# A change to a kernel

A Trainium2 kernel in raw Bass. Each change is traced through the code before it is run; then its result is given, and at the end why.

## The inputs

From the reference program:

~~~python
kernel_name = 'mk_cond_resid_d2_seqx_r2_8d22db'
~~~

The reference program's inputs, by name, type and shape:

~~~text
x: float32 [64, 128, 2048]
cond_128: float32 [64, 128]
fside_S_0: float32 [128]
L0_cond_weight: float32 [128, 32, 9]
L0_cond_c_weight: float32 [128, 128]
L1_cond_W0: float32 [128, 128]
L1_cond_b0: float32 [128]
L1_cond_W1: float32 [128, 128]
L1_cond_b1: float32 [128]
L1_cond_W2: float32 [128, 8]
L1_cond_b2: float32 [8]
L1_cond_weight: float32 [8, 128, 128, 1]
L1_cond_bias_k: float32 [8, 128]
~~~

## The kernel

This version passes the check below.

~~~python
from contextlib import ExitStack
import concourse.bass as bass
from concourse import mybir
F32 = mybir.dt.float32
F32R = mybir.dt.float32r
ALU = mybir.AluOpType
ACT = mybir.ActivationFunctionType
AX = mybir.AxisListType
P = 128
PH = 4
U = 4
Q = 32
DMA = 16
AHEAD = 4
LAG = 2
MIX_LATE = 2
OFFSETS = (0, 1, 4, 5, 8, 9, 2, 3, 6, 7, 10, 11)
def after(sample, lag):
    n, k = sample
    return n + (k + lag) // U, (k + lag) % U
def number(sample):
    n, k = sample
    return n * U + k
def done(sample, each=1, lag=0):
    n, k = sample
    return n * (U * each) + (k + 1 + lag) * each
def buf(sample):
    return sample[1] % 2
def uses(sample):
    n, k = sample
    return n * (U // 2) + k // 2
def at_least(eng, sem, value):
    if isinstance(value, int) and value <= 0:
        return
    eng.wait_ge(sem, value)
def cond_resid_kernel(nc, x, cond, bias, conv_w, ctx_w, w0, b0, w1, b1, w2, b2, mix_w, mix_b, out):
    NS, C, T = x.shape
    CG, K = conv_w.shape[1:]
    G = C // CG
    NK = mix_b.shape[0]
    N = T // PH
    M = K + PH - 1
    ROUNDS = NS // U
    PC = NK + 1
    CONV, MIX = 3 * M, 3 * G
    STEPS = CONV + MIX
    assert C == P and CG == Q and G == PH and N == 512 and K == 2 * PH + 1 and NS % U == 0
    assert NK * NS == 512 and LAG * (G - 1) < MIX + 1
    with ExitStack() as stack:
        def sb(name, shape, dt=F32):
            return stack.enter_context(nc.sbuf_tensor(name, shape, dt))
        def sem(name):
            return stack.enter_context(nc.semaphore(name))
        def two(make, name, *args):
            return [make(f"{name}{k}", *args) for k in range(2)]
        x_in = two(sb, "x_in", [P, T])
        x_ph = two(sb, "x_ph", [P, PH, N])
        x_hi = two(sb, "x_hi", [P, PH, N + 2], F32R)
        x_lo = two(sb, "x_lo", [P, PH, N + 2], F32R)
        def x_inner(tile):
            return tile[:, :, 1:N + 1]
        def x_halo(tile):
            return tile[:, :, 0:N + 2:N + 1]
        def x_at(tile, rows, m):
            return tile[rows, m % PH, m // PH:m // PH + N]
        y_hi = [sb(f"y_hi{k}", [P, G, N], F32R) for k in range(U)]
        y_lo = [sb(f"y_lo{k}", [P, G, N], F32R) for k in range(U)]
        z_out = two(sb, "z_out", [P, T])
        par = [sb(f"par{k}", [P, PC]) for k in range(U)]
        mix_prod = sb("mix_prod", [P, NK, P])
        mix_sum_f = sb("mix_sum_f", [P, P])
        mix_f = sb("mix_f", [P, P])
        mix_parts = two(sb, "mix_parts", [P, 2, P], F32R)
        mix_rep = two(sb, "mix_rep", [P, G, 2, P], F32R)
        mix_dram = [nc.dram_tensor(f"mix_dram{k}", [P, 2, P], F32, kind="Internal").ap() for k in range(2)]
        cw_hi = sb("cw_hi", [P, M, P], F32R)
        cw_lo = sb("cw_lo", [P, M, P], F32R)
        cw_nat = sb("cw_nat", [P, CG, K])
        wt_hi = sb("wt_hi", [P, K, Q], F32R)
        wt_lo = sb("wt_lo", [P, K, Q], F32R)
        ctxw_nat = sb("ctxw_nat", [P, P])
        cond_nat = sb("cond_nat", [NS, P])
        cond_t = sb("cond_t", [P, NS])
        ctxw_t = sb("ctxw_t", [P, P])
        w0_sb = sb("w0_sb", [P, P])
        w1_sb = sb("w1_sb", [P, P])
        w2_sb = sb("w2_sb", [P, NK])
        b2_sb = sb("b2_sb", [1, NK])
        cols = sb("cols", [P, 3])
        mixb_sb = sb("mixb_sb", [NK, P])
        mixw_nat = z_out[0][:, 0:NK * P].rearrange("o (k i) -> o k i", k=NK)
        mixw_t = sb("mixw_t", [P, NK, P])
        h1 = sb("h1", [P, NS])
        h2 = sb("h2", [P, NS])
        ident = sb("ident", [P, P])
        ones = sb("ones", [NS, P])
        spare = sb("spare", [1, 2])
        top = sb("top", [NS, 1])
        ntop = sb("ntop", [NS, 1])
        expd = sb("expd", [NS, NK])
        total = sb("total", [NS, 1])
        inv = sb("inv", [NS, 1])
        att = sb("att", [NS, NK])
        mixb_t = sb("mixb_t", [P, NK])
        aggb_prod = z_out[1][:, 0:NS * NK].rearrange("p (s k) -> p s k", k=NK)
        att_diag = z_out[1][0:NS, 1024:1024 + NS * NK].rearrange("p (s k) -> p s k", k=NK)
        ctx_c = sb("ctx_c", [P, NS])
        agg_b = sb("agg_b", [P, NS])
        table = sb("table", [P, NS, PC])
        ps = stack.enter_context(nc.psum_tensor("ps", [P, 8, 512], F32))
        y_ps = ps[:, 0:G, :]
        z_ps = ps[:, G:G + PH, :]
        wt_ps = ps[:, 0, 0:K * Q].rearrange("p (k o) -> p k o", k=K)
        cond_loaded = sem("cond_loaded")
        mlp_loaded = sem("mlp_loaded")
        mixw_loaded = sem("mixw_loaded")
        conv_w_loaded = sem("conv_w_loaded")
        ident_made = sem("ident_made")
        consts_made = sem("consts_made")
        cw_cleared = sem("cw_cleared")
        halos_cleared = sem("halos_cleared")
        taps_turned = sem("taps_turned")
        wt_split = sem("wt_split")
        cw_hi_placed = sem("cw_hi_placed")
        cw_lo_placed = sem("cw_lo_placed")
        cond_turned = sem("cond_turned")
        cond_copied = sem("cond_copied")
        mixw_turned = sem("mixw_turned")
        mixw_copied = sem("mixw_copied")
        mlp_mm = sem("mlp_mm")
        mlp_act = sem("mlp_act")
        soft = sem("soft")
        ctx_mm = sem("ctx_mm")
        ctx_made = sem("ctx_made")
        ctx_mix_mm = sem("ctx_mix_mm")
        att_mm = sem("att_mm")
        table_made = sem("table_made")
        x_loaded = two(sem, "x_loaded")
        x_split_ph = sem("x_split_ph")
        x_first_split = sem("x_first_split")
        x_first_half = sem("x_first_half")
        x_hi_made = sem("x_hi_made")
        x_lo_made = sem("x_lo_made")
        y_ready = sem("y_ready")
        y_hi_made = sem("y_hi_made")
        y_lo_made = sem("y_lo_made")
        par_made = sem("par_made")
        par_first = sem("par_first")
        prod_made = sem("prod_made")
        mix_sum = sem("mix_sum")
        mix_hi_made = sem("mix_hi_made")
        mix_made = sem("mix_made")
        mix_stored = two(sem, "mix_stored")
        mix_loaded = two(sem, "mix_loaded")
        z_ready = sem("z_ready")
        z_read = sem("z_read")
        z_last_read = two(sem, "z_last_read")
        z_stored = two(sem, "z_stored")
        def exists(sample):
            n, _ = sample
            return not isinstance(n, int) or 0 <= n < ROUNDS
        def is_sample(s, b):
            return isinstance(s[0], int) and number(s) == b
        def pipeline(eng, slot):
            last = ROUNDS - 1
            for s in range(2 * U):
                slot((s // U, s % U))
            with eng.Fori(2, last) as n:
                for k in range(U):
                    slot((n, k))
            for s in range(U * last, NS + 3):
                slot((s // U, s % U))
        def y_at(s):
            return z_ps if is_sample(s, 1) else y_ps
        def z_at(s):
            return y_ps if is_sample(s, NS - 2) else z_ps
        block = stack.enter_context(nc.Block())
        @block.sync
        def _(sp):
            def ahead(*values):
                for v in values:
                    if not isinstance(v, int):
                        sp.compute_val(v)
                return values
            def load(s):
                if not exists(s):
                    return
                b, taken = ahead(number(s), done(s, lag=-2))
                at_least(sp, x_split_ph, taken)
                sp.dma_start(x_in[buf(s)][:, :], x[b, :, :]).then_inc(x_loaded[buf(s)], DMA)
            def store_mix(s):
                if not exists(s):
                    return
                b = buf(s)
                made, taken = ahead(done(s), DMA * G * uses(s))
                sp.wait_ge(mix_made, made)
                at_least(sp, mix_loaded[b], taken)
                sp.dma_start(mix_dram[b][:, :, :], mix_parts[b][:, :, :].bitcast(F32)).then_inc(mix_stored[b], DMA)
            def load_mix(s):
                if not exists(s):
                    return
                b = buf(s)
                stored, mixed = ahead(DMA * (uses(s) + 1), done(s, PH, lag=-2))
                sp.wait_ge(mix_stored[b], stored)
                at_least(sp, z_ready, mixed)
                for r in range(PH):
                    sp.dma_start(mix_rep[b][Q * r:Q * r + Q, :, :, :].bitcast(F32).rearrange("c g h o -> c g (h o)"),
                                 mix_dram[b].rearrange("(g c) h o -> c g (h o)", g=G)).then_inc(mix_loaded[b], DMA)
            def store(s):
                if not exists(s) or is_sample(s, NS - 1):
                    return
                b, read = ahead(number(s), done(s, 2))
                sp.wait_ge(z_read, read)
                sp.dma_start(out[b, :, :], z_out[buf(s)][:, :]).then_inc(z_stored[buf(s)], DMA)
            sp.dma_start(cw_nat[:, :, :], conv_w[:, :, :]).then_inc(conv_w_loaded, DMA)
            load((0, 0))
            sp.dma_start(mixw_nat[:, :, :], mix_w.rearrange("k o i a -> o k (i a)")).then_inc(mixw_loaded, DMA)
            load((0, 1))
            load((0, 2))
            load((0, 3))
            def slot(s):
                load_mix(after(s, -1))
                store(after(s, -3))
                load(after(s, AHEAD))
                store_mix(s)
            pipeline(sp, slot)
            for h in range(2):
                sp.wait_ge(z_last_read[h], 2)
                sp.dma_start(out[NS - 1, :, h * (T // 2):(h + 1) * (T // 2)],
                             z_out[(NS - 1) % 2][:, h * (T // 2):(h + 1) * (T // 2)]).then_inc(z_stored[(NS - 1) % 2], DMA)
            sp.wait_ge(z_stored[0], DMA * (NS // 2))
            sp.wait_ge(z_stored[1], DMA * (NS // 2 + 1))
        @block.tensor
        def _(pe):
            pe.wait_ge(ident_made, 2)
            pe.wait_ge(conv_w_loaded, DMA)
            for k in range(K):
                for g in range(G):
                    rows = slice(Q * g, Q * g + Q)
                    mm = pe.matmul(wt_ps[rows, k, :], cw_nat[rows, :, k], ident[rows, rows],
                                   start=True, stop=k != K // 2)
                if k == K // 2:
                    for g in range(G):
                        rows = slice(Q * g, Q * g + Q)
                        mm = pe.matmul(wt_ps[rows, k, :], ident[rows, rows], ident[rows, rows],
                                       start=False, stop=True)
            mm.then_inc(taps_turned, 1)
            def keep_warm(times):
                for _ in range(times):
                    pe.matmul(ps[:, 3, 0:P], ident[:, :], ident[:, :], start=True, stop=True)
            def third_layer():
                pe.wait_ge(mlp_act, 2)
                pe.wait_ge(consts_made, 1)
                pe.matmul(ps[0:NS, 5, 0:NK], h2[:, :], w2_sb[:, :], start=True, stop=False)
                pe.matmul(ps[0:NS, 5, 0:NK], ones[0:1, 0:NS], b2_sb[:, :], start=False, stop=True).then_inc(mlp_mm, 1)
            def attention():
                pe.wait_ge(soft, 6)
                pe.wait_ge(mixw_copied, 1)
                pe.matmul(ps[:, 7, :], ones[:, :], att_diag.rearrange("p s k -> p (s k)"),
                          start=True, stop=True).then_inc(att_mm, 1)
            def context():
                pe.wait_ge(cond_copied, 3)
                pe.matmul(ps[:, 4, 0:NS], ctxw_t[:, :], cond_t[:, :], start=True, stop=True).then_inc(ctx_mm, 1)
            def context_mixed():
                pe.wait_ge(ctx_made, 1)
                for k in range(NK):
                    mm = pe.matmul(ps[:, 6, k * NS:(k + 1) * NS], mixw_t[:, k, :], ctx_c[:, :], start=True, stop=True)
                mm.then_inc(ctx_mix_mm, 1)
            between = {4: third_layer, 20: context, 23: attention, 29: context_mixed}
            def conv_step(s, g, i):
                if not exists(s):
                    return
                rows = slice(Q * g, Q * g + Q)
                if i == 0:
                    if g == 0:
                        if is_sample(s, 0):
                            pe.wait_ge(x_first_half, 1)
                        else:
                            pe.wait_ge(x_hi_made, done(s))
                    if is_sample(s, 1):
                        if g == 0:
                            pe.wait_ge(table_made, 2)
                    elif is_sample(s, 2):
                        pe.wait_ge(y_lo_made, g + 1)
                    elif not is_sample(s, 0):
                        pe.wait_ge(y_lo_made, done(s, G, lag=-2) + g + 1)
                if g == 0 and i == M and is_sample(s, 0):
                    pe.wait_ge(x_hi_made, 1)
                if g == 0 and i == 2 * M:
                    pe.wait_ge(x_lo_made, done(s))
                if i < 2 * M:
                    m, w, xx = OFFSETS[i // 2], (cw_hi, cw_lo)[i % 2], x_hi
                else:
                    m, w, xx = OFFSETS[i - 2 * M], cw_hi, x_lo
                mm = pe.matmul(y_at(s)[:, g, :], w[rows, m, :], x_at(xx[buf(s)], rows, m),
                               start=i == 0, stop=i == CONV - 1)
                if i == CONV - 1:
                    mm.then_inc(y_ready, 1)
            def mix_step(s, r, i):
                if not exists(s):
                    return
                rows = slice(Q * r, Q * r + Q)
                if i == 0:
                    if r == 0:
                        pe.wait_ge(mix_loaded[buf(s)], DMA * G * (uses(s) + 1))
                    if is_sample(s, 0):
                        pe.wait_ge(y_lo_made, G + r + 1)
                    elif is_sample(s, NS - 2):
                        pe.wait_ge(y_lo_made, G * (NS - 1) + r + 1)
                    elif is_sample(s, NS - 1):
                        if r % 2 == 0:
                            pe.wait_ge(z_read, 2 * (NS - 3) + r // 2 + 1)
                        if r == 0:
                            pe.wait_ge(y_lo_made, G * NS)
                    elif r % 2 == 0:
                        pe.wait_ge(z_read, done(s, 2, lag=-2) + r // 2 + 1)
                if i < 2 * G:
                    g, h, yy = i // 2, i % 2, y_hi
                else:
                    g, h, yy = i - 2 * G, 0, y_lo
                mm = pe.matmul(z_at(s)[:, r, :], mix_rep[buf(s)][rows, g, h, :], yy[s[1]][rows, g, :],
                               start=i == 0, stop=i == MIX - 1)
                if i == MIX - 1:
                    mm.then_inc(z_ready, 1)
            def steps(s):
                if isinstance(s[0], int) and number(s) < MIX_LATE:
                    return CONV
                if isinstance(s[0], int) and number(s) >= NS:
                    return MIX
                return CONV + MIX
            def step(s, t, i):
                if steps(s) == MIX:
                    mix_step(after(s, -MIX_LATE), t, i)
                elif i < CONV:
                    conv_step(s, t, i)
                else:
                    mix_step(after(s, -MIX_LATE), t, i - CONV)
            def slot(s):
                for i in range(steps(s)):
                    if is_sample(s, 0) and i in between:
                        between[i]()
                    for t in range(PH):
                        if i >= LAG * t:
                            step(s, t, i - LAG * t)
                        elif not is_sample(s, 0):
                            step(after(s, -1), t, i - LAG * t + steps(after(s, -1)))
            keep_warm(2)
            pe.wait_ge(cond_loaded, DMA * 3)
            pe.transpose(ps[:, 4, 0:NS], cond_nat[:, :], ident[0:NS, 0:NS])
            pe.transpose(ps[:, 4, 3 * P:3 * P + NK], mixb_sb[:, :], ident[0:NK, 0:NK])
            pe.transpose(ps[:, 4, P:2 * P], ctxw_nat[:, :], ident[:, :]).then_inc(cond_turned, 1)
            pe.wait_ge(mixw_loaded, DMA)
            for k in range(NK // 2):
                pe.transpose(ps[:, 6, k * P:k * P + P], mixw_nat[:, k, :], ident[:, :])
            pe.wait_ge(mlp_loaded, DMA * 7)
            pe.wait_ge(cond_copied, 1)
            pe.matmul(ps[:, 5, 0:NS], w0_sb[:, :], cond_t[:, :], start=True, stop=True).then_inc(mlp_mm, 1)
            for k in range(NK // 2, NK):
                mm = pe.transpose(ps[:, 7, (k - NK // 2) * P:(k - NK // 2) * P + P], mixw_nat[:, k, :], ident[:, :])
            mm.then_inc(mixw_turned, 1)
            pe.wait_ge(mlp_act, 1)
            pe.matmul(ps[:, 5, 0:NS], w1_sb[:, :], h1[:, :], start=True, stop=True).then_inc(mlp_mm, 1)
            keep_warm(4)
            pe.wait_ge(cw_hi_placed, PH)
            pe.wait_ge(cw_lo_placed, PH)
            pe.wait_ge(halos_cleared, 4)
            pipeline(pe, slot)
        @block.scalar
        def _(act):
            def split_phases(s):
                if not exists(s):
                    return
                act.wait_ge(x_loaded[buf(s)], DMA * (uses(s) + 1))
                at_least(act, x_lo_made, done(s, lag=-2))
                nc.scalar.activation(x_ph[buf(s)][:, :, :], x_in[buf(s)][:, :].rearrange("c (n q) -> c q n", q=PH),
                                     ACT.Copy).then_inc(x_split_ph, 1)
            def split_half(h):
                pair = slice(2 * h, 2 * h + 2)
                return nc.scalar.activation(x_ph[0][:, pair, :],
                                            x_in[0][:, :].rearrange("c (n q) -> c q n", q=PH)[:, pair, :], ACT.Copy)
            def round_y(s, g):
                if not exists(s):
                    return
                act.wait_ge(y_ready, done(s, G, lag=-1) + g + 1)
                if g == 0:
                    at_least(act, z_ready, done(s, PH, lag=-U))
                nc.scalar.activation(y_hi[s[1]][:, g, :], y_at(s)[:, g, :], ACT.Copy).then_inc(y_hi_made, 1)
            def take_z(s, h):
                if not exists(s) or is_sample(s, NS - 1):
                    return
                act.wait_ge(z_ready, done(s, PH, lag=-1) + 2 * h + 2)
                if h == 0:
                    act.wait_ge(par_made, done(s))
                    at_least(act, z_stored[buf(s)], DMA * uses(s))
                pair = slice(2 * h, 2 * h + 2)
                nc.scalar.activation(z_out[buf(s)][:, :].rearrange("c (n q) -> c n q", q=PH)[:, :, pair],
                                     z_at(s)[:, pair, :].rearrange("c q n -> c n q"),
                                     ACT.Identity, bias=par[s[1]][:, NK:NK + 1]).then_inc(z_read, 1)
            for to, of, loaded in (
                (cond_nat[:, :], cond[:, :], cond_loaded),
                (ctxw_nat[:, :], ctx_w[:, :], cond_loaded),
                (mixb_sb[:, :], mix_b[:, :], cond_loaded),
                (w0_sb[:, :], w0[:, :], mlp_loaded),
                (cols[:, 1:2], b0.rearrange("(c a) -> c a", a=1), mlp_loaded),
                (w1_sb[:, :], w1[:, :], mlp_loaded),
                (cols[:, 2:3], b1.rearrange("(c a) -> c a", a=1), mlp_loaded),
                (w2_sb[:, :], w2[:, :], mlp_loaded),
                (b2_sb[:, :], b2.rearrange("(a k) -> a k", a=1), mlp_loaded),
                (cols[:, 0:1], bias.rearrange("(c a) -> c a", a=1), mlp_loaded),
            ):
                act.dma_start(to, of).then_inc(loaded, DMA)
            act.wait_ge(consts_made, 1)
            nc.scalar.activation(spare[0:1, 0:1], ones[0:1, 0:1], ACT.Gelu)
            act.wait_ge(x_loaded[0], DMA)
            split_half(0).then_inc(x_first_split, 1)
            act.wait_ge(mlp_loaded, DMA * 7)
            act.wait_ge(mlp_mm, 1)
            nc.scalar.activation(h1[:, :], ps[:, 5, 0:NS], ACT.Gelu, bias=cols[:, 1:2]).then_inc(mlp_act, 1)
            split_half(1).then_inc(x_split_ph, 1)
            act.wait_ge(mlp_mm, 2)
            nc.scalar.activation(h2[:, :], ps[:, 5, 0:NS], ACT.Gelu, bias=cols[:, 2:3]).then_inc(mlp_act, 1)
            nc.scalar.activation(spare[0:1, 1:2], ones[0:1, 0:1], ACT.Exp)
            act.wait_ge(soft, 2)
            nc.scalar.activation(expd[:, :], ps[0:NS, 5, 0:NK], ACT.Exp, bias=ntop[:, 0:1]).then_inc(mlp_act, 1)
            split_phases((0, 1))
            def slot(s):
                take_z(after(s, -3), 0)
                take_z(after(s, -3), 1)
                split_phases(after(s, 2))
                for g in range(G):
                    round_y(s, g)
            pipeline(act, slot)
            act.wait_ge(par_made, NS)
            act.wait_ge(z_stored[(NS - 1) % 2], DMA * (NS // 2 - 1))
            act.wait_ge(z_ready, PH * (NS - 1) + 2)
            for h in range(2):
                n = slice(h * (N // 2), (h + 1) * (N // 2))
                nc.scalar.activation(z_out[(NS - 1) % 2][:, :].rearrange("c (n q) -> c n q", q=PH)[:, n, 0:2],
                                     z_ps[:, 0:2, n].rearrange("c q n -> c n q"),
                                     ACT.Identity, bias=par[U - 1][:, NK:NK + 1]).then_inc(z_last_read[h], 1)
        @block.vector
        def _(dve):
            def round_x(s):
                if not exists(s):
                    return
                dve.wait_ge(x_split_ph, done(s))
                at_least(dve, y_ready, done(s, G, lag=-2))
                nc.vector.tensor_copy(x_inner(x_hi[buf(s)]), x_ph[buf(s)][:, :, :]).then_inc(x_hi_made, 1)
            def rest_x(s):
                if not exists(s):
                    return
                dve.wait_ge(x_hi_made, done(s))
                nc.vector.tensor_tensor(x_inner(x_lo[buf(s)]), x_ph[buf(s)][:, :, :],
                                        x_inner(x_hi[buf(s)]).bitcast(F32), ALU.subtract).then_inc(x_lo_made, 1)
            def rest_y(s, g):
                if not exists(s):
                    return
                dve.wait_ge(y_hi_made, done(s, G, lag=-1) + g + 1)
                if g == 0:
                    at_least(dve, z_ready, done(s, PH, lag=-U))
                nc.vector.tensor_tensor(y_lo[s[1]][:, g, :], y_at(s)[:, g, :], y_hi[s[1]][:, g, :].bitcast(F32),
                                        ALU.subtract).then_inc(y_lo_made, 1)
            dve.wait_ge(taps_turned, 1)
            nc.vector.tensor_copy(wt_hi[:, :, :], wt_ps).then_inc(wt_split, 1)
            dve.wait_ge(wt_split, 1)
            nc.vector.tensor_tensor(wt_lo[:, :, :], wt_ps, wt_hi[:, :, :].bitcast(F32),
                                    ALU.subtract).then_inc(wt_split, 1)
            dve.wait_ge(cond_turned, 1)
            nc.vector.tensor_copy(cond_t[:, :], ps[:, 4, 0:NS]).then_inc(cond_copied, 1)
            dve.wait_ge(wt_split, 2)
            dve.wait_ge(cw_cleared, 2)
            for r in range(PH):
                nc.vector.tensor_copy(cw_lo[:, r:r + K, Q * r:Q * r + Q], wt_lo[:, :, :].bitcast(F32)
                                      ).then_inc(cw_lo_placed, 1)
            dve.wait_ge(x_first_split, 1)
            nc.vector.tensor_copy(x_inner(x_hi[0])[:, 0:2, :], x_ph[0][:, 0:2, :]).then_inc(x_first_half, 1)
            dve.wait_ge(x_split_ph, 1)
            nc.vector.tensor_copy(x_inner(x_hi[0])[:, 2:4, :], x_ph[0][:, 2:4, :]).then_inc(x_hi_made, 1)
            dve.wait_ge(mlp_mm, 3)
            nc.vector.tensor_reduce(top[:, :], ps[0:NS, 5, 0:NK], AX.X, ALU.max).then_inc(soft, 1)
            dve.wait_ge(soft, 1)
            nc.vector.tensor_scalar(ntop[:, :], top[:, :], -1.0, None, ALU.mult).then_inc(soft, 1)
            dve.wait_ge(x_first_half, 1)
            rest_x((0, 0))
            dve.wait_ge(mlp_act, 3)
            nc.vector.tensor_reduce(total[:, :], expd[:, :], AX.X, ALU.add).then_inc(soft, 1)
            dve.wait_ge(soft, 3)
            nc.vector.reciprocal(inv[:, :], total[:, :]).then_inc(soft, 1)
            dve.wait_ge(soft, 4)
            nc.vector.tensor_scalar(att[:, :], expd[:, :], inv[:, 0:1], None, ALU.mult).then_inc(soft, 1)
            nc.vector.tensor_copy(ctxw_t[:, :], ps[:, 4, P:2 * P]).then_inc(cond_copied, 1)
            nc.vector.tensor_copy(mixb_t[:, :], ps[:, 4, 3 * P:3 * P + NK]).then_inc(cond_copied, 1)
            dve.wait_ge(mixw_turned, 1)
            nc.vector.tensor_copy(mixw_t[:, :, :].rearrange("i k o -> i (k o)"),
                                  ps[:, 6:8, :].rearrange("i b n -> i (b n)")).then_inc(mixw_copied, 1)
            dve.wait_ge(soft, 5)
            nc.vector.tensor_tensor(att_diag, ident[0:NS, 0:NS].unsqueeze(2).broadcast_to([NS, NS, NK]),
                                    att[:, :].unsqueeze(1).broadcast_to([NS, NS, NK]), ALU.mult).then_inc(soft, 1)
            dve.wait_ge(ctx_mm, 1)
            nc.vector.tensor_scalar(ctx_c[:, :], ps[:, 4, 0:NS], cols[:, 0:1], None, ALU.add).then_inc(ctx_made, 1)
            dve.wait_ge(att_mm, 1)
            nc.vector.tensor_copy(table[:, :, 0:NK], ps[:, 7, :].rearrange("p (s k) -> p s k", k=NK)
                                  ).then_inc(table_made, 1)
            dve.wait_ge(ctx_mix_mm, 1)
            nc.vector.tensor_tensor(aggb_prod, ps[:, 6, :].rearrange("p (k s) -> p s k", k=NK),
                                    mixb_t[:, :].unsqueeze(1).broadcast_to([P, NS, NK]),
                                    ALU.add).then_inc(table_made, 1)
            round_x((0, 1))
            rest_x((0, 1))
            def finish_table():
                dve.wait_ge(table_made, 2)
                nc.vector.tensor_tensor(aggb_prod, aggb_prod, table[:, :, 0:NK], ALU.mult).then_inc(table_made, 1)
                dve.wait_ge(table_made, 3)
                nc.vector.tensor_reduce(agg_b[:, :], aggb_prod, AX.X, ALU.add).then_inc(table_made, 1)
                dve.wait_ge(table_made, 4)
                nc.vector.tensor_tensor(table[:, :, NK:NK + 1].rearrange("p s a -> p (s a)"), agg_b[:, :],
                                        ctx_c[:, :], ALU.add).then_inc(table_made, 1)
            def slot(s):
                if not is_sample(s, 0):
                    round_x(after(s, 1))
                    rest_x(after(s, 1))
                for g in range(G):
                    rest_y(s, g)
                if is_sample(s, 0):
                    finish_table()
            pipeline(dve, slot)
            dve.wait_ge(par_made, NS)
            dve.wait_ge(z_stored[(NS - 1) % 2], DMA * (NS // 2 - 1))
            dve.wait_ge(z_ready, PH * NS)
            for h in range(2):
                n = slice(h * (N // 2), (h + 1) * (N // 2))
                nc.vector.tensor_scalar(z_out[(NS - 1) % 2][:, :].rearrange("c (n q) -> c n q", q=PH)[:, n, 2:4],
                                        z_ps[:, 2:4, n].rearrange("c q n -> c n q"),
                                        par[U - 1][:, NK:NK + 1], None, ALU.add).then_inc(z_last_read[h], 1)
        @block.gpsimd
        def _(pool):
            nc.gpsimd.memset(ident[:, :], 0.0).then_inc(ident_made, 1)
            pool.wait_ge(ident_made, 1)
            nc.gpsimd.affine_select(out=ident[:, :], in_=ident[:, :], compare_op=ALU.not_equal, fill=1.0,
                                    base=0, pattern=[[-1, P]], channel_multiplier=1).then_inc(ident_made, 1)
            nc.gpsimd.memset(ones[:, :], 1.0).then_inc(consts_made, 1)
            for part in (cw_hi, cw_lo):
                nc.gpsimd.memset(part[:, :, :].bitcast(F32), 0.0).then_inc(cw_cleared, 1)
            for part in (x_hi, x_lo):
                for k in range(2):
                    nc.gpsimd.memset(x_halo(part[k]).bitcast(F32), 0.0).then_inc(halos_cleared, 1)
            pool.wait_ge(wt_split, 1)
            pool.wait_ge(cw_cleared, 1)
            for r in range(PH):
                nc.gpsimd.tensor_copy(cw_hi[:, r:r + K, Q * r:Q * r + Q], wt_hi[:, :, :].bitcast(F32)
                                      ).then_inc(cw_hi_placed, 1)
            def mix_matrix(s):
                if not exists(s):
                    return
                at_least(pool, z_read, done(s, 2, lag=-U))
                if is_sample(s, 0):
                    nc.gpsimd.tensor_copy(par[0][:, 0:NK], table[:, 0, 0:NK]).then_inc(par_first, 1)
                    pool.wait_ge(par_first, 1)
                else:
                    nc.gpsimd.tensor_copy(par[s[1]][:, :], table[:, number(s), :]).then_inc(par_made, 1)
                    pool.wait_ge(par_made, done(s))
                for k in range(0, NK, NK // 2):
                    ks = slice(k, k + NK // 2)
                    nc.gpsimd.tensor_tensor(mix_prod[:, ks, :], mixw_t[:, ks, :],
                                            par[s[1]][:, ks].unsqueeze(2).broadcast_to([P, NK // 2, P]),
                                            ALU.mult).then_inc(prod_made, 1)
                pool.wait_ge(prod_made, done(s, 2))
                for n, half in enumerate((4, 2)):
                    nc.gpsimd.tensor_tensor(mix_prod[:, 0:half, :], mix_prod[:, 0:half, :],
                                            mix_prod[:, half:2 * half, :], ALU.add).then_inc(mix_sum, 1)
                    pool.wait_ge(mix_sum, done(s, 3, lag=-1) + n + 1)
                nc.gpsimd.tensor_tensor(mix_sum_f[:, :], mix_prod[:, 0, :], mix_prod[:, 1, :],
                                        ALU.add).then_inc(mix_sum, 1)
                pool.wait_ge(mix_sum, done(s, 3))
                nc.gpsimd.tensor_tensor(mix_f[:, :], mix_sum_f[:, :], ident[:, :], ALU.add)
                at_least(pool, mix_stored[buf(s)], DMA * uses(s))
                nc.gpsimd.tensor_tensor(mix_parts[buf(s)][:, 0, :], mix_sum_f[:, :], ident[:, :],
                                        ALU.add).then_inc(mix_hi_made, 1)
                pool.wait_ge(mix_hi_made, done(s))
                nc.gpsimd.tensor_tensor(mix_parts[buf(s)][:, 1, :], mix_f[:, :],
                                        mix_parts[buf(s)][:, 0, :].bitcast(F32),
                                        ALU.subtract).then_inc(mix_made, 1)
                pool.wait_ge(mix_made, done(s))
                if is_sample(s, 0):
                    pool.wait_ge(table_made, 5)
                    nc.gpsimd.tensor_copy(par[0][:, NK:PC], table[:, 0, NK:PC]).then_inc(par_made, 1)
            pool.wait_ge(table_made, 1)
            pool.wait_ge(mixw_copied, 1)
            pipeline(pool, mix_matrix)
_INS = ["x", "cond_128", "fside_S_0", "L0_cond_weight", "L0_cond_c_weight", "L1_cond_W0", "L1_cond_b0",
        "L1_cond_W1", "L1_cond_b1", "L1_cond_W2", "L1_cond_b2", "L1_cond_weight", "L1_cond_bias_k"]
def kernel(**inputs):
    import numpy as np
    import concourse.bacc as bacc
    from concourse.bass_utils import run_bass_kernel_spmd
    nc = bacc.Bacc("TRN2", target_bir_lowering=False, num_devices=1)
    arrays, args = {}, []
    for name in _INS:
        a = np.ascontiguousarray(inputs[name])
        arrays[f"in_{name}_dram"] = a
        args.append(nc.dram_tensor(f"in_{name}_dram", a.shape, mybir.dt.from_np(a.dtype), kind="ExternalInput").ap())
    shape = inputs["x"].shape
    args.append(nc.dram_tensor("out_dram", shape, F32, kind="ExternalOutput").ap())
    cond_resid_kernel(nc, *args)
    r = run_bass_kernel_spmd(nc, [arrays], core_ids=[0])
    return r.results[0]["out_dram"]
~~~

## The check

Each version is built for the chip and then run in the instruction-level simulator with its race detector on. The run must end, and the outputs must be finite and agree with the reference within bounds. A version can fail by a data race, a semaphore race, a deadlock, NaN or inf, wrong values, a read of memory that it has not written, or a refusal by the build. The simulator fills memory that was never written with NaN and refuses most reads of bytes that still belong to an earlier tile.

## Change 1, to the kernel above

~~~diff
--- before.py
+++ after.py
@@ -14,7 +14,7 @@
 AHEAD = 4
 LAG = 2
 MIX_LATE = 2
-OFFSETS = (0, 1, 4, 5, 8, 9, 2, 3, 6, 7, 10, 11)
+OFFSETS = (0, 4, 8, 1, 5, 9, 2, 6, 10, 3, 7, 11)
 def after(sample, lag):
     n, k = sample
     return n + (k + lag) // U, (k + lag) % U
@@ -71,7 +71,7 @@
         mix_sum_f = sb("mix_sum_f", [P, P])
         mix_f = sb("mix_f", [P, P])
         mix_parts = two(sb, "mix_parts", [P, 2, P], F32R)
-        mix_rep = two(sb, "mix_rep", [P, G, 2, P], F32R)
+        mix_rep = [sb(f"mix_rep{k}", [P, G, 2, P], F32R) for k in range(3)]
         mix_dram = [nc.dram_tensor(f"mix_dram{k}", [P, 2, P], F32, kind="Internal").ap() for k in range(2)]
         cw_hi = sb("cw_hi", [P, M, P], F32R)
         cw_lo = sb("cw_lo", [P, M, P], F32R)
@@ -112,6 +112,7 @@
         z_ps = ps[:, G:G + PH, :]
         wt_ps = ps[:, 0, 0:K * Q].rearrange("p (k o) -> p k o", k=K)
         cond_loaded = sem("cond_loaded")
+        later_loaded = sem("later_loaded")
         mlp_loaded = sem("mlp_loaded")
         mixw_loaded = sem("mixw_loaded")
         conv_w_loaded = sem("conv_w_loaded")
@@ -137,8 +138,7 @@
         table_made = sem("table_made")
         x_loaded = two(sem, "x_loaded")
         x_split_ph = sem("x_split_ph")
-        x_first_split = sem("x_first_split")
-        x_first_half = sem("x_first_half")
+        x_first_phase = sem("x_first_phase")
         x_hi_made = sem("x_hi_made")
         x_lo_made = sem("x_lo_made")
         y_ready = sem("y_ready")
@@ -174,6 +174,8 @@
             return z_ps if is_sample(s, 1) else y_ps
         def z_at(s):
             return y_ps if is_sample(s, NS - 2) else z_ps
+        def rep_at(s):
+            return mix_rep[2 if is_sample(s, NS - 1) else buf(s)]
         block = stack.enter_context(nc.Block())
         @block.sync
         def _(sp):
@@ -185,7 +187,9 @@
             def load(s):
                 if not exists(s):
                     return
-                b, taken = ahead(number(s), done(s, lag=-2))
+                b, taken = ahead(number(s), done(s, lag=-3))
+                if is_sample(s, 2):
+                    sp.wait_ge(x_lo_made, 1)
                 at_least(sp, x_split_ph, taken)
                 sp.dma_start(x_in[buf(s)][:, :], x[b, :, :]).then_inc(x_loaded[buf(s)], DMA)
             def store_mix(s):
@@ -202,9 +206,10 @@
                 b = buf(s)
                 stored, mixed = ahead(DMA * (uses(s) + 1), done(s, PH, lag=-2))
                 sp.wait_ge(mix_stored[b], stored)
-                at_least(sp, z_ready, mixed)
+                if not is_sample(s, NS - 1):
+                    at_least(sp, z_ready, mixed)
                 for r in range(PH):
-                    sp.dma_start(mix_rep[b][Q * r:Q * r + Q, :, :, :].bitcast(F32).rearrange("c g h o -> c g (h o)"),
+                    sp.dma_start(rep_at(s)[Q * r:Q * r + Q, :, :, :].bitcast(F32).rearrange("c g h o -> c g (h o)"),
                                  mix_dram[b].rearrange("(g c) h o -> c g (h o)", g=G)).then_inc(mix_loaded[b], DMA)
             def store(s):
                 if not exists(s) or is_sample(s, NS - 1):
@@ -215,6 +220,7 @@
             sp.dma_start(cw_nat[:, :, :], conv_w[:, :, :]).then_inc(conv_w_loaded, DMA)
             load((0, 0))
             sp.dma_start(mixw_nat[:, :, :], mix_w.rearrange("k o i a -> o k (i a)")).then_inc(mixw_loaded, DMA)
+            sp.wait_ge(mlp_loaded, DMA * 6)
             load((0, 1))
             load((0, 2))
             load((0, 3))
@@ -248,6 +254,14 @@
             def keep_warm(times):
                 for _ in range(times):
                     pe.matmul(ps[:, 3, 0:P], ident[:, :], ident[:, :], start=True, stop=True)
+            def second_layer():
+                pe.wait_ge(mlp_act, 1)
+                pe.matmul(ps[:, 5, 0:NS], w1_sb[:, :], h1[:, :], start=True, stop=True).then_inc(mlp_mm, 1)
+            def turn_mixw():
+                pe.wait_ge(mixw_loaded, DMA)
+                for k in range(NK):
+                    mm = pe.transpose(ps[:, 6 + k // 4, k % 4 * P:k % 4 * P + P], mixw_nat[:, k, :], ident[:, :])
+                mm.then_inc(mixw_turned, 1)
             def third_layer():
                 pe.wait_ge(mlp_act, 2)
                 pe.wait_ge(consts_made, 1)
@@ -259,14 +273,16 @@
                 pe.matmul(ps[:, 7, :], ones[:, :], att_diag.rearrange("p s k -> p (s k)"),
                           start=True, stop=True).then_inc(att_mm, 1)
             def context():
-                pe.wait_ge(cond_copied, 3)
+                pe.wait_ge(cond_copied, 2)
                 pe.matmul(ps[:, 4, 0:NS], ctxw_t[:, :], cond_t[:, :], start=True, stop=True).then_inc(ctx_mm, 1)
             def context_mixed():
                 pe.wait_ge(ctx_made, 1)
+                pe.wait_ge(later_loaded, DMA * 2)
+                pe.transpose(ps[:, 4, 3 * P:3 * P + NK], mixb_sb[:, :], ident[0:NK, 0:NK])
                 for k in range(NK):
                     mm = pe.matmul(ps[:, 6, k * NS:(k + 1) * NS], mixw_t[:, k, :], ctx_c[:, :], start=True, stop=True)
                 mm.then_inc(ctx_mix_mm, 1)
-            between = {4: third_layer, 20: context, 23: attention, 29: context_mixed}
+            between = {5: second_layer, 7: context, 10: third_layer, 12: turn_mixw, 23: attention, 26: context_mixed}
             def conv_step(s, g, i):
                 if not exists(s):
                     return
@@ -274,7 +290,7 @@
                 if i == 0:
                     if g == 0:
                         if is_sample(s, 0):
-                            pe.wait_ge(x_first_half, 1)
+                            pe.wait_ge(x_first_phase, 1)
                         else:
                             pe.wait_ge(x_hi_made, done(s))
                     if is_sample(s, 1):
@@ -284,7 +300,9 @@
                         pe.wait_ge(y_lo_made, g + 1)
                     elif not is_sample(s, 0):
                         pe.wait_ge(y_lo_made, done(s, G, lag=-2) + g + 1)
-                if g == 0 and i == M and is_sample(s, 0):
+                if g == 0 and i in (6, 12) and is_sample(s, 0):
+                    pe.wait_ge(x_first_phase, i // 6 + 1)
+                if g == 0 and i == 18 and is_sample(s, 0):
                     pe.wait_ge(x_hi_made, 1)
                 if g == 0 and i == 2 * M:
                     pe.wait_ge(x_lo_made, done(s))
@@ -318,7 +336,7 @@
                     g, h, yy = i // 2, i % 2, y_hi
                 else:
                     g, h, yy = i - 2 * G, 0, y_lo
-                mm = pe.matmul(z_at(s)[:, r, :], mix_rep[buf(s)][rows, g, h, :], yy[s[1]][rows, g, :],
+                mm = pe.matmul(z_at(s)[:, r, :], rep_at(s)[rows, g, h, :], yy[s[1]][rows, g, :],
                                start=i == 0, stop=i == MIX - 1)
                 if i == MIX - 1:
                     mm.then_inc(z_ready, 1)
@@ -344,23 +362,14 @@
                             step(s, t, i - LAG * t)
                         elif not is_sample(s, 0):
                             step(after(s, -1), t, i - LAG * t + steps(after(s, -1)))
-            keep_warm(2)
-            pe.wait_ge(cond_loaded, DMA * 3)
-            pe.transpose(ps[:, 4, 0:NS], cond_nat[:, :], ident[0:NS, 0:NS])
-            pe.transpose(ps[:, 4, 3 * P:3 * P + NK], mixb_sb[:, :], ident[0:NK, 0:NK])
+            keep_warm(5)
+            pe.wait_ge(cond_loaded, DMA * 2)
+            pe.transpose(ps[:, 4, 0:NS], cond_nat[:, :], ident[0:NS, 0:NS]).then_inc(cond_turned, 1)
             pe.transpose(ps[:, 4, P:2 * P], ctxw_nat[:, :], ident[:, :]).then_inc(cond_turned, 1)
-            pe.wait_ge(mixw_loaded, DMA)
-            for k in range(NK // 2):
-                pe.transpose(ps[:, 6, k * P:k * P + P], mixw_nat[:, k, :], ident[:, :])
-            pe.wait_ge(mlp_loaded, DMA * 7)
+            pe.wait_ge(mlp_loaded, DMA * 6)
             pe.wait_ge(cond_copied, 1)
             pe.matmul(ps[:, 5, 0:NS], w0_sb[:, :], cond_t[:, :], start=True, stop=True).then_inc(mlp_mm, 1)
-            for k in range(NK // 2, NK):
-                mm = pe.transpose(ps[:, 7, (k - NK // 2) * P:(k - NK // 2) * P + P], mixw_nat[:, k, :], ident[:, :])
-            mm.then_inc(mixw_turned, 1)
-            pe.wait_ge(mlp_act, 1)
-            pe.matmul(ps[:, 5, 0:NS], w1_sb[:, :], h1[:, :], start=True, stop=True).then_inc(mlp_mm, 1)
-            keep_warm(4)
+            keep_warm(1)
             pe.wait_ge(cw_hi_placed, PH)
             pe.wait_ge(cw_lo_placed, PH)
             pe.wait_ge(halos_cleared, 4)
@@ -374,10 +383,9 @@
                 at_least(act, x_lo_made, done(s, lag=-2))
                 nc.scalar.activation(x_ph[buf(s)][:, :, :], x_in[buf(s)][:, :].rearrange("c (n q) -> c q n", q=PH),
                                      ACT.Copy).then_inc(x_split_ph, 1)
-            def split_half(h):
-                pair = slice(2 * h, 2 * h + 2)
-                return nc.scalar.activation(x_ph[0][:, pair, :],
-                                            x_in[0][:, :].rearrange("c (n q) -> c q n", q=PH)[:, pair, :], ACT.Copy)
+            def round_phase(q):
+                return nc.scalar.activation(x_inner(x_hi[0])[:, q, :],
+                                            x_in[0][:, :].rearrange("c (n q) -> c q n", q=PH)[:, q, :], ACT.Copy)
             def round_y(s, g):
                 if not exists(s):
                     return
@@ -399,26 +407,28 @@
             for to, of, loaded in (
                 (cond_nat[:, :], cond[:, :], cond_loaded),
                 (ctxw_nat[:, :], ctx_w[:, :], cond_loaded),
-                (mixb_sb[:, :], mix_b[:, :], cond_loaded),
                 (w0_sb[:, :], w0[:, :], mlp_loaded),
                 (cols[:, 1:2], b0.rearrange("(c a) -> c a", a=1), mlp_loaded),
                 (w1_sb[:, :], w1[:, :], mlp_loaded),
                 (cols[:, 2:3], b1.rearrange("(c a) -> c a", a=1), mlp_loaded),
                 (w2_sb[:, :], w2[:, :], mlp_loaded),
                 (b2_sb[:, :], b2.rearrange("(a k) -> a k", a=1), mlp_loaded),
-                (cols[:, 0:1], bias.rearrange("(c a) -> c a", a=1), mlp_loaded),
+                (mixb_sb[:, :], mix_b[:, :], later_loaded),
+                (cols[:, 0:1], bias.rearrange("(c a) -> c a", a=1), later_loaded),
             ):
                 act.dma_start(to, of).then_inc(loaded, DMA)
             act.wait_ge(consts_made, 1)
             nc.scalar.activation(spare[0:1, 0:1], ones[0:1, 0:1], ACT.Gelu)
             act.wait_ge(x_loaded[0], DMA)
-            split_half(0).then_inc(x_first_split, 1)
-            act.wait_ge(mlp_loaded, DMA * 7)
+            round_phase(0).then_inc(x_first_phase, 1)
+            round_phase(1).then_inc(x_first_phase, 1)
+            act.wait_ge(mlp_loaded, DMA * 6)
             act.wait_ge(mlp_mm, 1)
             nc.scalar.activation(h1[:, :], ps[:, 5, 0:NS], ACT.Gelu, bias=cols[:, 1:2]).then_inc(mlp_act, 1)
-            split_half(1).then_inc(x_split_ph, 1)
+            round_phase(2).then_inc(x_first_phase, 1)
             act.wait_ge(mlp_mm, 2)
             nc.scalar.activation(h2[:, :], ps[:, 5, 0:NS], ACT.Gelu, bias=cols[:, 2:3]).then_inc(mlp_act, 1)
+            round_phase(3).then_inc(x_hi_made, 1)
             nc.scalar.activation(spare[0:1, 1:2], ones[0:1, 0:1], ACT.Exp)
             act.wait_ge(soft, 2)
             nc.scalar.activation(expd[:, :], ps[0:NS, 5, 0:NK], ACT.Exp, bias=ntop[:, 0:1]).then_inc(mlp_act, 1)
@@ -443,7 +453,7 @@
             def round_x(s):
                 if not exists(s):
                     return
-                dve.wait_ge(x_split_ph, done(s))
+                dve.wait_ge(x_split_ph, done(s, lag=-1))
                 at_least(dve, y_ready, done(s, G, lag=-2))
                 nc.vector.tensor_copy(x_inner(x_hi[buf(s)]), x_ph[buf(s)][:, :, :]).then_inc(x_hi_made, 1)
             def rest_x(s):
@@ -465,47 +475,53 @@
             dve.wait_ge(wt_split, 1)
             nc.vector.tensor_tensor(wt_lo[:, :, :], wt_ps, wt_hi[:, :, :].bitcast(F32),
                                     ALU.subtract).then_inc(wt_split, 1)
-            dve.wait_ge(cond_turned, 1)
-            nc.vector.tensor_copy(cond_t[:, :], ps[:, 4, 0:NS]).then_inc(cond_copied, 1)
             dve.wait_ge(wt_split, 2)
             dve.wait_ge(cw_cleared, 2)
             for r in range(PH):
                 nc.vector.tensor_copy(cw_lo[:, r:r + K, Q * r:Q * r + Q], wt_lo[:, :, :].bitcast(F32)
                                       ).then_inc(cw_lo_placed, 1)
-            dve.wait_ge(x_first_split, 1)
-            nc.vector.tensor_copy(x_inner(x_hi[0])[:, 0:2, :], x_ph[0][:, 0:2, :]).then_inc(x_first_half, 1)
-            dve.wait_ge(x_split_ph, 1)
-            nc.vector.tensor_copy(x_inner(x_hi[0])[:, 2:4, :], x_ph[0][:, 2:4, :]).then_inc(x_hi_made, 1)
+            dve.wait_ge(cond_turned, 1)
+            nc.vector.tensor_copy(cond_t[:, :], ps[:, 4, 0:NS]).then_inc(cond_copied, 1)
+            dve.wait_ge(cond_turned, 2)
+            nc.vector.tensor_copy(ctxw_t[:, :], ps[:, 4, P:2 * P]).then_inc(cond_copied, 1)
+            def rest_half(h):
+                pair = slice(2 * h, 2 * h + 2)
+                return nc.vector.tensor_tensor(x_inner(x_lo[0])[:, pair, :],
+                                               x_in[0][:, :].rearrange("c (n q) -> c q n", q=PH)[:, pair, :],
+                                               x_inner(x_hi[0])[:, pair, :].bitcast(F32), ALU.subtract)
+            dve.wait_ge(x_first_phase, 2)
+            rest_half(0)
             dve.wait_ge(mlp_mm, 3)
             nc.vector.tensor_reduce(top[:, :], ps[0:NS, 5, 0:NK], AX.X, ALU.max).then_inc(soft, 1)
             dve.wait_ge(soft, 1)
             nc.vector.tensor_scalar(ntop[:, :], top[:, :], -1.0, None, ALU.mult).then_inc(soft, 1)
-            dve.wait_ge(x_first_half, 1)
-            rest_x((0, 0))
+            dve.wait_ge(x_hi_made, 1)
+            rest_half(1).then_inc(x_lo_made, 1)
             dve.wait_ge(mlp_act, 3)
             nc.vector.tensor_reduce(total[:, :], expd[:, :], AX.X, ALU.add).then_inc(soft, 1)
             dve.wait_ge(soft, 3)
             nc.vector.reciprocal(inv[:, :], total[:, :]).then_inc(soft, 1)
             dve.wait_ge(soft, 4)
             nc.vector.tensor_scalar(att[:, :], expd[:, :], inv[:, 0:1], None, ALU.mult).then_inc(soft, 1)
-            nc.vector.tensor_copy(ctxw_t[:, :], ps[:, 4, P:2 * P]).then_inc(cond_copied, 1)
-            nc.vector.tensor_copy(mixb_t[:, :], ps[:, 4, 3 * P:3 * P + NK]).then_inc(cond_copied, 1)
+            dve.wait_ge(soft, 5)
+            nc.vector.tensor_tensor(att_diag, ident[0:NS, 0:NS].unsqueeze(2).broadcast_to([NS, NS, NK]),
+                                    att[:, :].unsqueeze(1).broadcast_to([NS, NS, NK]), ALU.mult).then_inc(soft, 1)
             dve.wait_ge(mixw_turned, 1)
             nc.vector.tensor_copy(mixw_t[:, :, :].rearrange("i k o -> i (k o)"),
                                   ps[:, 6:8, :].rearrange("i b n -> i (b n)")).then_inc(mixw_copied, 1)
-            dve.wait_ge(soft, 5)
-            nc.vector.tensor_tensor(att_diag, ident[0:NS, 0:NS].unsqueeze(2).broadcast_to([NS, NS, NK]),
-                                    att[:, :].unsqueeze(1).broadcast_to([NS, NS, NK]), ALU.mult).then_inc(soft, 1)
+            dve.wait_ge(later_loaded, DMA * 2)
             dve.wait_ge(ctx_mm, 1)
             nc.vector.tensor_scalar(ctx_c[:, :], ps[:, 4, 0:NS], cols[:, 0:1], None, ALU.add).then_inc(ctx_made, 1)
             dve.wait_ge(att_mm, 1)
             nc.vector.tensor_copy(table[:, :, 0:NK], ps[:, 7, :].rearrange("p (s k) -> p s k", k=NK)
                                   ).then_inc(table_made, 1)
+            round_x((0, 1))
             dve.wait_ge(ctx_mix_mm, 1)
+            nc.vector.tensor_copy(mixb_t[:, :], ps[:, 4, 3 * P:3 * P + NK]).then_inc(cond_copied, 1)
+            dve.wait_ge(cond_copied, 3)
             nc.vector.tensor_tensor(aggb_prod, ps[:, 6, :].rearrange("p (k s) -> p s k", k=NK),
                                     mixb_t[:, :].unsqueeze(1).broadcast_to([P, NS, NK]),
                                     ALU.add).then_inc(table_made, 1)
-            round_x((0, 1))
             rest_x((0, 1))
             def finish_table():
                 dve.wait_ge(table_made, 2)
~~~

### Trace

1. Hunks in order.
- `OFFSETS` regrouped by phase `m % PH`: 0,4,8 / 1,5,9 / 2,6,10 / 3,7,11.
- `mix_rep` grows to three tiles; `rep_at` gives sample NS-1 tile 2.
- New semaphores `later_loaded`, `x_first_phase`; `x_first_split`, `x_first_half` removed.
- `load`: `x_split_ph` lag -3, extra `x_lo_made` wait for sample 2.
- `load_mix`: no `z_ready` wait for NS-1. SP waits `mlp_loaded` 96.
- PE: `second_layer`, `turn_mixw` and the `mixb_sb` transpose move into `between` (banks 4, 5, 6, 7); conv waits per phase.
- PE prologue: two `cond_turned` increments, `keep_warm` counts.
- ACT: `round_phase` writes `x_hi[0]` from `x_in[0]`; DMA regrouping.
- DVE: `round_x` lag -1, `rest_half`, copies reordered.

2. Shapes. K=9, M=12, CONV=36, MIX=12, T=2048; the halving (4, 2) gives NK=8, NS=64. The new tile is 4·2·128·4 = 4096 bytes a partition. Bytes per partition: x_in 16384, x_ph 16384, x_hi and x_lo 4·8224 = 32896, y 65536, z_out 16384, par 144, mix_prod 4096, mix_sum_f and mix_f 1024, mix_parts 2048, mix_rep 12288, cw 12288, cw_nat 1152, wt 2304, ctxw_nat, cond_nat, ctxw_t, w0, w1, mixb_sb, ident, ones 8·512 = 4096, cond_t, h1, h2, ctx_c, agg_b 1280, mixw_t 4096, table 2304, small tiles about 200. The total is about 194900 bytes, 190 KiB, against the roughly 208 KiB usable that the Trainium skill, "SBUF — State Buffer", gives. It fits.

3. `x_split_ph` count. Sample 0 no longer increments it, so the split of sample s brings it to s. `round_x` waits `done(s, lag=-1)` = s: sample 1 waits 1. `load(s)` overwrites the buffer read by split s-2 and waits `done(s, lag=-3)` = s-2: sample 3 waits 1, sample 4 waits 2, sample 63 waits 61. Sample 2 waits 0, and `sp.wait_ge(x_lo_made, 1)` stands in. Does that cover all readers of `x_in[0]`? `rest_half(1)` increments it after `x_hi_made` 1, which `round_phase(3)` raises behind phases 0 to 2 on ACT. `rest_half(0)` has no increment and precedes `rest_half(1)` on DVE; DVE waits on `soft` 1 from a later instruction in between. No fault follows here.

4. Phases against `OFFSETS`. i=0..5 use m 0,4,8 (phase 0, `x_first_phase` 1); i=6..11 phase 1 (wait 6//6+1 = 2); i=12..17 phase 2 (wait 3); i=18..23 phase 3 (`x_hi_made` 1); i=24 waits `x_lo_made` 1. Groups g>0 lag by 2g steps and come after these waits. All twelve m appear once, so the sum is the same. `x_hi_made`: ACT gives 1; `round_x((0,1))` gives 2 after `x_split_ph` 1, issued by ACT after `round_phase(3)`. ACT writing an F32R tile already occurs in `round_y` on `y_hi`, an SBUF tile of the same dtype, with output in SBUF here too.

5. Deadlock? PE step 5 needs `mlp_act` 1 (h1, after `mlp_mm` 1 in the prologue). Step 7 needs `cond_copied` 2, early on DVE. Step 10 needs h2, after `mlp_mm` 2. Step 12 phase 2 is issued before h2. Step 18 phase 3 follows h2. Step 23 needs `soft` 6 and `mixw_copied`: DVE needs `mlp_mm` 3 (step 10), `x_hi_made` 1, `mlp_act` 3, `mixw_turned` (step 12); all are earlier. Step 26 needs `ctx_made`, after `ctx_mm` (step 7). `round_x((0,1))` needs `load((0,1))`, which waits only on `mlp_loaded` 96. No cycle.

6. DMA counts. `cond_loaded` 2 DMAs, waits 32; `mlp_loaded` 6 DMAs, waits 96; `later_loaded` 2 DMAs, waits 32 on PE and DVE. Each wait is the full total. `cols[:, 0:1]` is read after `later_loaded` 32.

7. Bank 4 at the start. PE issues
`pe.transpose(ps[:, 4, 0:NS], ...).then_inc(cond_turned, 1)` then
`pe.transpose(ps[:, 4, P:2 * P], ...).then_inc(cond_turned, 1)`.
DVE runs `dve.wait_ge(cond_turned, 1)` and copies `ps[:, 4, 0:NS]` over partitions 0 to 127. The second transpose writes columns 128..255 of bank 4 on all 128 partitions. Is the DVE read ordered with that write? PE waits on nothing between the two transposes, so the write is not after the read. DVE's earlier waits are `taps_turned`, `wt_split`, `cw_cleared`; none depends on the second transpose, and value 1 of `cond_turned` is met by the first alone. The wait for 2 comes only after the `cond_t` copy. In the old code the single increment sat on the last bank 4 transpose, which closed this. The Trainium skill, "PSUM — Partial Sum Buffer", states that two engines on one bank and quadrant collide even on disjoint columns, and that PSUM is guarded by bank, not address. The pair is unordered.

8. Bank 4 later. `context` overwrites `ps[:, 4, 0:NS]` after `cond_copied` 2, both copies done. Its `start=True` clears bits only, and `ctxw` has been copied. The `mixb_sb` transpose waits `ctx_made` 1, after DVE's read. `mixb_t` is copied after `ctx_mix_mm`, raised by a later matmul; matmuls complete in program order by that same page. `cond_copied` 3 orders the same-engine read of `mixb_t`. Sample 1's conv into banks 4..7 waits `table_made` 2, after that copy.

9. Banks 5, 6, 7. `second_layer` waits h1's read, `third_layer` h2's. `attention` writes bank 7 after `mixw_copied`. `context_mixed` writes bank 6 after `ctx_made`, which DVE raises after the `mixw_t` copy. DVE's table copy of bank 7 runs beside writes to banks 4 and 6 only. Bank 0: conv follows `cw_lo_placed`, after the `wt_ps` reads. These close.

10. Removed `z_ready` wait for sample 63. Tile 2 of `mix_rep` is fresh, so no reader is overwritten, and `mix_step` reads it through `rep_at`. The semaphore is still `mix_loaded[1]`. PE waits `64·(uses+1)` = 1984 for sample 61; the loads of 63 take it from 1984 to 2048. Can they increment before that wait is passed? `load_mix(63)` waits `mix_stored[1]` for 63; `store_mix(63)` waited `mix_loaded[1] >= 64·31` = 1984, so loads of 61 had fully landed, and the value 1984 is met by those alone. Whether PE has passed its wait: SP's `store(60)` waited for `z_read` of 60, and PE's wait for mix 61 comes later, so it may see a value above 1984, still implying 61's data. Any semaphore complaint here would come at the end of the run.

11. Forecast. Counts, shapes, space and values hold, and no cycle forms. The read of bank 4 for `cond_t` has no ordering with the `ctxw_nat` transpose into the same bank on any schedule, and it lies in the prologue. In time the two may not overlap, since DVE first does four `cw_lo` copies, and a detector that works by byte would not see it; that leaves a chance of a pass. The end-of-run `mix_loaded` matter ranks below it. The expected first failure is a PSUM bank conflict, reported as a data race.

Verdict before the run: it fails with a data race (chance of passing: 30 in 100).

### Result

The version failed with a data race.

~~~text
PsumBankConflict: PSUM bank conflict (core 0): DVE READ(ps) and the earlier PE WRITE(ps) both use PSUM bank 4, partitions 0-31, and nothing orders them: the earlier instruction is PE instruction #47 and engine DVE is only synchronized with PE instructions through #46.
Prior Instruction I-426 :  PE Matmult out=[dt.float32@ps_set+2176:[[4096, 128], [1, 128]]] in=[dt.float32@ident_set:[[128, 128], [1, 128]], dt.float32@ctxw_nat_set:[[128, 128], [1, 128]]] start_tensor_calc=True stop_tensor_calc=True is_transpose=True tile_size=(128, 128) tile_position=(0, 0)  update:S[cond_turned]++1
Current Instruction I-4185 : DVE TensorCopy wait:S[cond_turned]>=1 out=[dt.float32@cond_t_set:[[64, 128], [1, 64]]] in=[dt.float32@ps_set+2048:[[4096, 128], [1, 64]]]  update:S[cond_copied]++1
Prior Instruction Traceback:
  File
~~~

## Trying a fix

Step 7 already found this fault. The message matches it: DVE TensorCopy into `cond_t` waits for `cond_turned` 1, the prior Matmult (I-426, PE #47) is the `ctxw_nat` transpose at `ps_set+2176`, and DVE is synchronized only through #46. Both use bank 4, so the wait must count that transpose.

~~~diff
--- before.py
+++ after.py
@@ -481,7 +481,6 @@
                 nc.vector.tensor_copy(cw_lo[:, r:r + K, Q * r:Q * r + Q], wt_lo[:, :, :].bitcast(F32)
                                       ).then_inc(cw_lo_placed, 1)
-            dve.wait_ge(cond_turned, 1)
+            dve.wait_ge(cond_turned, 2)
             nc.vector.tensor_copy(cond_t[:, :], ps[:, 4, 0:NS]).then_inc(cond_copied, 1)
-            dve.wait_ge(cond_turned, 2)
             nc.vector.tensor_copy(ctxw_t[:, :], ps[:, 4, P:2 * P]).then_inc(cond_copied, 1)
             def rest_half(h):
~~~

Waiting for 2 puts both bank 4 transposes before either DVE copy, and `context` writes the bank only after `cond_copied` 2. The second transpose waits for nothing DVE makes, so no cycle forms, and no count or space changes. The later bank handovers, the `x_in[0]` reload and the unguarded `mix_loaded` increments for sample 63 trace as ordered. The main risk is a fault further on that the early stop hid. Chance of passing: 87 in 100.

The patched version passed the check.

The run confirms that waiting for `cond_turned` 2 satisfies the check and that no further fault was hidden; the patched version was not run on a chip. The patch cures the fault. It gives up the overlap of the `cond_t` copy with the `ctxw_nat` transpose, and the first transpose's own increment no longer releases anything alone; it only counts toward the 2. Moving that transpose and its copy to a bank free until `turn_mixw` is another place to mend.

## Why change 1 failed

The rule comes from the Trainium skill, "PSUM — Partial Sum Buffer": a PE write and a DVE read in one bank and quadrant collide even on disjoint columns. In the earlier kernel the single increment sat on the last bank 4 transpose of the prologue, so DVE's wait covered every write before it.

On a chip an overlap would raise a collision error and could corrupt `cond_t`; whether the two overlap in time is not run.

The trace in hindsight. The bank 4 step (7) decided it. One statement in step 9 is too narrow: the table copy of bank 7 also runs beside the conv matmuls of sample 0 into banks 0 to 3, not only beside writes to banks 4 and 6; none of these is bank 7, so its conclusion holds. The result settles the doubt in step 11: for this PE write and this DVE read in PSUM, the detector checks by bank and by ordering, not by byte or by timing. The `mix_loaded[1]` doubt of step 10 also closes: the loads of sample 63 are ordered after the increments that PE's wait for 1984 counts, because `store_mix` of 63 waited for that value, and such increments are safe. The patched version keeps those lines and passed. It also keeps the unincremented `rest_half(0)` of step 3, to which the check did not object. The shapes in step 2 were inferred from the asserts and the halving, and the message confirms 64 samples through the width of `cond_t`.

To carry over. When one semaphore increment after several PE writes is split so that a reader can start earlier, check whether any later PE write lands in the same PSUM bank and quadrant as that early read with nothing ordering the two; disjoint columns do not separate them.
